# A change to a kernel

A Trainium2 kernel in raw Bass. Each change is traced through the code before it is run; then its result is given, and at the end why.

## The reference

~~~python
import numpy as np
import jax
import jax.numpy as jnp
def _softmax(x, axis=-1):
    return jax.nn.softmax(x, axis=axis)
def _gelu(x):
    return jax.nn.gelu(x, approximate=True)
def _silu(x):
    return jax.nn.silu(x)
def _sigmoid(x):
    return jax.nn.sigmoid(x)
def _layernorm(x, axis=-1, eps=1e-05):
    m = jnp.mean(x, axis=axis, keepdims=True)
    v = jnp.var(x, axis=axis, keepdims=True)
    return (x - m) / jnp.sqrt(v + eps)
def _scatter_add(tgt, idx, src, axis=0):
    return tgt.at[idx].add(src)
def _segment_sum(src, seg, n):
    return jax.ops.segment_sum(src, seg, n)
kernel_name = 'mk_seq_preln_d1_jaxref_r8_c82277'
def setup_inputs(seed: int=0):
    np.random.seed(seed)
    _w = jnp.asarray
    def _L0_attn_setup():
        import jax, jax.numpy as jnp
        import numpy as np
        D_ATT_IN = 128
        NUM_HEADS = 16
        D_Q = 64
        D_V = 64
        D_MODEL = 128
        def _trunc_normal(key, shape, std):
            return jax.random.truncated_normal(key, -3.0, 3.0, shape, dtype=jnp.float32) * std
        key = jax.random.key(seed)
        k_x, k_q, k_k, k_v, k_o = jax.random.split(key, 5)
        def init_w(k, out_f, in_f):
            s = np.sqrt(2.0 / (in_f + out_f))
            return _trunc_normal(k, (out_f, in_f), s)
        return {'in_features': jax.random.normal(k_x, (4, 256, D_ATT_IN), dtype=jnp.float32), 'w_q': init_w(k_q, NUM_HEADS * D_Q, D_ATT_IN), 'w_k': init_w(k_k, NUM_HEADS * D_Q, D_ATT_IN), 'w_v': init_w(k_v, NUM_HEADS * D_V, D_ATT_IN), 'w_o': init_w(k_o, D_MODEL, NUM_HEADS * D_V)}
    _L0_attn_in = _L0_attn_setup()
    def _L0_ffn_setup():
        import jax, jax.numpy as jnp
        import numpy as np
        E, K, D, H = (8, 2, 128, 256)
        B, S = (1, 128)
        def _grouped_swiglu(x_sorted, counts, w1, w2, w3):
            if hasattr(jax.lax, 'ragged_dot'):
                gs = counts.astype(jnp.int32)
                h = jax.nn.silu(jax.lax.ragged_dot(x_sorted, w1, gs)) * jax.lax.ragged_dot(x_sorted, w3, gs)
                return jax.lax.ragged_dot(h, w2, gs)
            pos = jnp.arange(x_sorted.shape[0])
            eid = jnp.searchsorted(jnp.cumsum(counts), pos, side='right')
            out = jnp.zeros((x_sorted.shape[0], w2.shape[-1]), x_sorted.dtype)
            for e in range(w1.shape[0]):
                xm = jnp.where((eid == e)[:, None], x_sorted, 0.0)
                he = jax.nn.silu(xm @ w1[e]) * (xm @ w3[e])
                out = out + he @ w2[e]
            return out
        key = jax.random.key(seed)
        k0, k1, k2, k3, k4 = jax.random.split(key, 5)
        sD = 1.0 / np.sqrt(D)
        sH = 1.0 / np.sqrt(H)
        return {'hidden_states': jax.random.normal(k0, (B, S, D), jnp.float32), 'gate_w': jax.random.normal(k1, (E, D), jnp.float32) * sD, 'w1': jax.random.normal(k2, (E, D, H), jnp.float32) * sD, 'w2': jax.random.normal(k3, (E, H, D), jnp.float32) * sH, 'w3': jax.random.normal(k4, (E, D, H), jnp.float32) * sD}
    _L0_ffn_in = _L0_ffn_setup()
    _d = {'L0_attn_in_features': _L0_attn_in['in_features'], 'L0_attn_w_q': _L0_attn_in['w_q'], 'L0_attn_w_k': _L0_attn_in['w_k'], 'L0_attn_w_v': _L0_attn_in['w_v'], 'L0_attn_w_o': _L0_attn_in['w_o'], 'L0_ffn_gate_w': _L0_ffn_in['gate_w'], 'L0_ffn_w1': _L0_ffn_in['w1'], 'L0_ffn_w2': _L0_ffn_in['w2'], 'L0_ffn_w3': _L0_ffn_in['w3']}
    _x0 = _d['L0_attn_in_features']
    _d['L0_attn_in_features'] = jax.random.normal(jax.random.fold_in(jax.random.key(seed), 1), (4, 1024, 128), dtype=_x0.dtype)
    del _x0
    return _d
def reference(L0_attn_in_features, L0_attn_w_q, L0_attn_w_k, L0_attn_w_v, L0_attn_w_o, L0_ffn_gate_w, L0_ffn_w1, L0_ffn_w2, L0_ffn_w3):
    def _L0_attn_ref(in_features, w_q, w_k, w_v, w_o):
        import jax, jax.numpy as jnp
        import numpy as np
        D_ATT_IN = 128
        NUM_HEADS = 16
        D_Q = 64
        D_V = 64
        D_MODEL = 128
        def _trunc_normal(key, shape, std):
            return jax.random.truncated_normal(key, -3.0, 3.0, shape, dtype=jnp.float32) * std
        q = jnp.einsum('oi,bsi->bso', w_q, in_features)
        k = jnp.einsum('oi,bsi->bso', w_k, in_features)
        v = jnp.einsum('oi,bsi->bso', w_v, in_features)
        s = in_features.shape[-2]
        scores = jnp.einsum('bqd,bkd->bqk', q, k) / jnp.sqrt(jnp.asarray(k.shape[-1], q.dtype))
        causal = jnp.tril(jnp.ones((s, s), dtype=bool))
        scores = jnp.where(causal[None, :, :], scores, -jnp.inf)
        att = jax.nn.softmax(scores, axis=-1)
        ctx = jnp.einsum('bqk,bkd->bqd', att, v)
        return jnp.einsum('oi,bsi->bso', w_o, ctx)
    def _L0_ffn_ref(hidden_states, gate_w, w1, w2, w3):
        import jax, jax.numpy as jnp
        import numpy as np
        E, K, D, H = (8, 2, 128, 256)
        B, S = (1, 128)
        def _grouped_swiglu(x_sorted, counts, w1, w2, w3):
            if hasattr(jax.lax, 'ragged_dot'):
                gs = counts.astype(jnp.int32)
                h = jax.nn.silu(jax.lax.ragged_dot(x_sorted, w1, gs)) * jax.lax.ragged_dot(x_sorted, w3, gs)
                return jax.lax.ragged_dot(h, w2, gs)
            pos = jnp.arange(x_sorted.shape[0])
            eid = jnp.searchsorted(jnp.cumsum(counts), pos, side='right')
            out = jnp.zeros((x_sorted.shape[0], w2.shape[-1]), x_sorted.dtype)
            for e in range(w1.shape[0]):
                xm = jnp.where((eid == e)[:, None], x_sorted, 0.0)
                he = jax.nn.silu(xm @ w1[e]) * (xm @ w3[e])
                out = out + he @ w2[e]
            return out
        x = hidden_states.reshape(-1, D)
        N = x.shape[0]
        scores = jax.nn.softmax(x @ gate_w.T, axis=-1)
        top_scores, sel = jax.lax.top_k(scores, K)
        sel_flat = sel.T.reshape(-1)
        scores_flat = top_scores.T.reshape(-1)
        order = jnp.argsort(sel_flat, stable=True)
        tok_sorted = order % N
        scores_sorted = scores_flat[order]
        counts = jnp.bincount(sel_flat, length=E)
        x_sorted = x[tok_sorted]
        y = _grouped_swiglu(x_sorted, counts, w1, w2, w3)
        weighted = y * scores_sorted[:, None]
        out = jnp.zeros((N, D), x.dtype).at[tok_sorted].add(weighted)
        return out.reshape(hidden_states.shape)
    x = L0_attn_in_features
    x = x + _L0_attn_ref(_layernorm(x, axis=-1), L0_attn_w_q, L0_attn_w_k, L0_attn_w_v, L0_attn_w_o)
    x = x + _L0_ffn_ref(_layernorm(x, axis=-1), L0_ffn_gate_w, L0_ffn_w1, L0_ffn_w2, L0_ffn_w3)
    return x
_drawn_inputs = setup_inputs
def setup_inputs(seed=0):
    import zlib
    import numpy as np
    out = dict(_drawn_inputs(seed))
    spreads = {}
    factors = {}
    for name, (base, spread) in spreads.items():
        noise = np.random.default_rng([zlib.crc32(name.encode()), seed]).standard_normal(out[name].shape)
        drawn = base * np.exp(spread * noise) if base else spread * noise
        out[name] = jnp.asarray(drawn.astype(out[name].dtype))
    for name, factor in factors.items():
        out[name] = (out[name] * factor).astype(out[name].dtype)
    return out
~~~

## The kernel

This version passes the check below. Parts that the changes do not touch are left out, as marked.

~~~python
from contextlib import ExitStack
import numpy as np
import concourse.bass as bass
from concourse import mybir
P = 128
B, S, D = 4, 1024, 128
E, H, K = 8, 256, 2
F_ATT = 1024
EPS = 1e-5
N_TOK = B * S
QT = S // P
N_TILES = B * QT
# ... lines 13 to 19 left out
assert sorted(ORDER) == list(range(N_TILES))
# ... lines 21 to 27 left out
ROW = D + 4
VG = D + E
COL_DEST, COL_W = D, D + 1
STRETCH = N_TOK + P
LANES = 8
OUT_LANES = 2 * LANES
MOST_TILES = (K * N_TOK + E * (P - 1)) // P
NT = MOST_TILES
LISTED = -(-NT // LANES) * LANES
SPARE = LISTED - K * N_TOK // P
HALF = 4
ROWS_HALF = K * P * sum(n for _, n in GROUPS[:HALF + 1])
# ... lines 40 to 43 left out
LEVELS = (HALF, FAR, len(GROUPS) - 1, len(GROUPS) - 1)
SEG = len(LEVELS) * E
NT1 = LISTED - NT0
assert (ROWS_HALF + E * (P - 1)) // P - NT0 <= NEAR
assert (K * P * sum(n for _, n in GROUPS[:FAR + 1]) + E * (P - 1)) // P <= LATER
assert GROUPS[-1][1] > SOWN
N_PARTS = 5
REST_AT = [8, 9, 10, 12, 14, 16, 18]
M0 = NT0 // LANES
XS_ROWS = E * STRETCH + SPARE * P
YB_ROWS = K * N_TOK + (E + SPARE) * P
MASK = -3.0e38
IN_RANGE = "counts add up to K * N_TOK, and the expert number of a list entry is clamped to E - 1"
WIDE = H // P * D
SET = 2 * H
LIST0 = 4
RING, AHEAD = 4, 3
LEAD, LAG = 4, 3
FIN = 4
SOW_LAG = 5
STORED = (K * P * (N_TILES - SOWN) + E * (P - 1)) // P
BY_PE = NT - STORED
NF = N_TILES // FIN
ZF = 8
CHUNKS = [(0, 2), (4, 4), (6, 4), (12, 4), (14, 4), (20, 4), (22, 4), (28, 2)]
N_EARLY, N_LATER = 5, 7
FETCH_AT = [66, 67, 68, 69, 70]
N_SOON, ADD_AT = 3, [59, 61, 63]
REST_OF = (STORED // OUT_LANES, STORED % OUT_LANES)
def pieces(c):
    a, apart = CHUNKS[c]
    return [(a, FIN)] if apart == 2 and c < NF - 1 else [(a, 2), (a + apart, 2)]
assert all(sorted(ORDER[c * FIN:(c + 1) * FIN]) == [n + i for n, z in pieces(c) for i in range(z)] for c in range(NF))
XT_LEAD, TV_LEAD, S_LEAD = 3, 2, 1
STAT1_GROUP, STAT1_EARLY = 4, 12
WARM, WARM_ON = 5, 8
NORM1_LEAD, NORM1_BY_DVE = 4, 8
PV_LAG, X1_LAG, NORM2_LAG = 1, 2, 3
ROUTE_LAG, RANK_LAG, WEIGH_LAG = 2, 3, 4
def build(nc, x, w_q, w_k, w_v, w_o, gate_w, w1, w2, w3, out):
    f32, bf16, f16 = mybir.dt.float32, mybir.dt.bfloat16, mybir.dt.float16
    i32, u32 = mybir.dt.int32, mybir.dt.uint32
    ALU, ACT, AX = mybir.AluOpType, mybir.ActivationFunctionType, mybir.AxisListType
    ds = bass.ds
    xs = nc.dram_tensor("expert_rows", (XS_ROWS, ROW), f32, kind="Internal").ap()
    yb = nc.dram_tensor("choice_rows", (YB_ROWS, D), f32, kind="Internal").ap()
    ctx = ExitStack()
    with ctx:
        def sb(name, shape, dt=f32):
            return ctx.enter_context(nc.sbuf_tensor(name, shape, dt))
        def pb(name):
            return ctx.enter_context(nc.psum_tensor(name, [P, 512], f32))
        def sem(name):
            return ctx.enter_context(nc.semaphore(name))
        X = sb("X", [P, N_TILES, VG])
# ... lines 99 to 103 left out
        gw_sb, gwc = sb("gw_sb", [E, D]), sb("gwc", [E, D])
# ... lines 105 to 108 left out
        before = sb("before", [P, P], f16)
# ... lines 110 to 113 left out
        dests = sb("dests", [P, N_TILES, K])
        xn = sb("xn", [P, 4, D])
# ... lines 116 to 131 left out
        rows = sb("rows", [P, ROWS_RING, K, ROW])
# ... lines 133 to 135 left out
        hot = sb("hot", [P, N_TILES, K, E], f16)
        counted = sb("counted", [P, NG + 1, 1 + MOST, E], f16)
        picked = sb("picked", [P, 2, MOST, K, E])
        slots = sb("slots", [P, N_TILES, K], u32)
# ... lines 140 to 151 left out
        padrows = sb("padrows", [P, E + SPARE, ROW])
# ... lines 153 to 155 left out
        ysb, ycol = sb("ysb", [P, OUT_LANES, D]), sb("ycol", [P, OUT_LANES, COL_W + 1 - COL_DEST])
# ... lines 157 to 159 left out
        yf = TLf[:, 0:ZF * K * FIN * D].rearrange("p (z k i d) -> p z k i d", z=ZF, k=K, i=FIN)
        assert ZF >= NF
# ... lines 162 to 164 left out
        x_head, x_next, x_mid, x_tail, x_far = sem("x_head"), sem("x_next"), sem("x_mid"), sem("x_tail"), sem("x_far")
        wqk_lo_in, wqk_hi_in, wv_in, wo_in, gw_in, w_in = sem("wqk_lo_in"), sem("wqk_hi_in"), sem("wv_in"), sem("wo_in"), sem("gw_in"), sem("w_in")
        const0, ident_rdy, consts, pads_rdy = sem("const0"), sem("ident_rdy"), sem("consts"), sem("pads_rdy")
        A_mm, woT_mm, M_mm, gwT_mm = sem("A_mm"), sem("woT_mm"), sem("M_mm"), sem("gwT_mm")
        A_rdy, M_rdy, gwT_rdy = sem("A_rdy"), sem("M_rdy"), sem("gwT_rdy")
        gsum_rdy, gmean_rdy, gwc_rdy = sem("gsum_rdy"), sem("gmean_rdy"), sem("gwc_rdy")
        MT_mm, MT_rdy, MG_mm, MG_rdy = sem("MT_mm"), sem("MT_rdy"), sem("MG_mm"), sem("MG_rdy")
        xg_rdy = sem("xg_rdy")
        sd1_rdy, nmr1_rdy, dtop_rdy = sem("sd1_rdy"), sem("nmr1_rdy"), sem("dtop_rdy")
        woT_lo_rdy, woT_hi_rdy = sem("woT_lo_rdy"), sem("woT_hi_rdy")
        bn1_rdy, mv1_rdy, ve1_rdy, rstd1_rdy = sem("bn1_rdy"), sem("mv1_rdy"), sem("ve1_rdy"), sem("rstd1_rdy")
        bn2_rdy, mv2_rdy, ve2_rdy, rstd2_rdy = sem("bn2_rdy"), sem("mv2_rdy"), sem("ve2_rdy"), sem("rstd2_rdy")
        xn_rdy, xx_mm, xx_ev, tl_mm, tl_ev = sem("xn_rdy"), sem("xx_mm"), sem("xx_ev"), sem("tl_mm"), sem("tl_ev")
        s_mm, max_rdy, p_rdy = sem("s_mm"), sem("max_rdy"), sem("p_rdy")
        pt_mm, pt_ev, pv_mm, rinv_rdy, x1_rdy = sem("pt_mm"), sem("pt_ev"), sem("pv_mm"), sem("rinv_rdy"), sem("x1_rdy")
        x2_rdy, top_rdy, topi_rdy = sem("x2_rdy"), sem("top_rdy"), sem("topi_rdy")
        dlog_rdy, elog_rdy, hot_rdy, chosen_rdy = sem("dlog_rdy"), sem("elog_rdy"), sem("hot_rdy"), sem("chosen_rdy")
        seen_rdy, rank_mm, place_rdy = sem("seen_rdy"), sem("rank_mm"), sem("place_rdy")
        esum_rdy, einv_rdy, row_rdy = sem("esum_rdy"), sem("einv_rdy"), sem("row_rdy")
        scattered = [sem(f"scattered{gr}") for gr in range(NG)]
        held = sem("held")
        listing, list_rdy, pad0_rdy, padded = sem("listing"), sem("list_rdy"), sem("pad0_rdy"), sem("padded")
        xt_in = [sem(f"xt_in{j}") for j in range(LANES)]
        y_out = [sem(f"y_out{q}") for q in range(OUT_LANES)]
        head_mm, step_mm, xT_rdy, sil_rdy, g_rdy = (
            sem("head_mm"), sem("step_mm"), sem("xT_rdy"), sem("sil_rdy"), sem("g_rdy"))
        ycol_rdy = sem("ycol_rdy")
        Wt_rdy, y_rdy = sem("Wt_rdy"), sem("y_rdy")
        y_zero, low_rdy, lowf_rdy, pick_rdy, sown_mm = (
            sem("y_zero"), sem("low_rdy"), sem("lowf_rdy"), sem("pick_rdy"), sem("sown_mm"))
        sum2, last0, last1 = sem("sum2"), sem("last0"), sem("last1")
        assert NF - N_EARLY == LAG
        yf_in = [sem(f"yf_in{j}") for j in range(ZF)]
        sum0, sum1, out_done = sem("sum0"), sem("sum1"), sem("out_done")
        N_DESTS = 2 + (NF - 2) // 2
        N_CONST, N_PADS, M_TILES = 6, 11 + K * N_DESTS, LISTED // LANES
        ov = out.rearrange("b (i p) d -> p (b i) d", p=P)
        def is_tile(u):
            return 0 <= u < N_TILES
        def blocks(u):
            return token_tile(u) % QT + 1
        def first_key(u):
            return token_tile(u) // QT * QT
        def chunks(u):
            return sum(-(-blocks(v) // 4) for v in range(u))
        def token_tile(u):
            return ORDER[u]
        def group_at(s, lag):
            return next((gr for gr, (a, n) in enumerate(GROUPS) if a + n - 1 + lag == s), None)
        def wait(eng, semaphore, count):
            if count > 0:
                eng.wait_ge(semaphore, count)
        def has_xx(s):
            return is_tile(s + XT_LEAD)
        def has_tl(s):
            return is_tile(s + TV_LEAD)
        def n_xx(s):
            return sum(has_xx(z) for z in range(-XT_LEAD, s + 1))
        def n_tl(s):
            return sum(has_tl(z) for z in range(-TV_LEAD, s + 1))
# ... lines 225 to 227 left out
        assert not any(wide(u) and u % 2 for u in range(N_TILES - XT_LEAD))
# ... lines 229 to 231 left out
        assert RANK_LAG <= LANES
        assert BY_PE <= len(pick) and STORED // OUT_LANES == (NT - 1) // OUT_LANES
        LAST = NF - 1
        yv = yb[0:K * N_TOK, :].rearrange("(k c p i) d -> p k c i d", k=K, c=NF, i=FIN)
# ... lines 236 to 240 left out
        LAST_TURN = NT - LEAD
        ACC = [bank[7], bank[6]]
        def sown_at(i):
            return (ACC[0], 0) if i < SOWN - 2 else (ACC[1], (i - SOWN + 2) * D)
# ... lines 245 to 250 left out
        assert pair_bank(LAST_TURN - 1) == 6 and pair_bank(LAST_TURN - 2) == 7 and STORED >= LAST_TURN - LAG
        assert all(pair_before(t) == t - RING for t in range(LANES, LAST_TURN + 1))
        def stores_in(eng, t0, t1):
            for q in range(OUT_LANES):
                if len(range(q, t1, OUT_LANES)) > len(range(q, t0, OUT_LANES)):
                    eng.wait_ge(y_out[q], 16 * len(range(q, t1, OUT_LANES)))
        def fetch_last(eng, k):
            eng.dma_start(yf[:, LAST, k, :, :], yv[:, k, LAST, :, :]).then_inc(yf_in[LAST], 16)
        def write_last(eng, h):
            n, z = pieces(LAST)[h]
            eng.wait_ge(last1, h + 1)
            eng.dma_start(ov[:, n:n + z, :], X[:, n:n + z, 0:D]).then_inc(out_done, 16)
        block = ctx.enter_context(nc.Block())
        @block.sync
        def _(sp):
            xv = x.rearrange("b (i p) d -> p b i d", p=P)
            Xv = X[:, :, 0:D].rearrange("p (b i) d -> p b i d", b=B)
            sp.dma_start(wo_sb, w_o).then_inc(wo_in, 16)
            H2 = HALF_QT // 2
            sp.dma_start(Xv[:, 0, 0:HALF_QT, :], xv[:, 0, 0:HALF_QT, :]).then_inc(x_head, 16)
            sp.dma_start(wv_sb, w_v.rearrange("(p c) i -> p c i", p=P)).then_inc(wv_in, 16)
            wqv, wkv = (w.rearrange("(p c) i -> p c i", p=P) for w in (w_q, w_k))
            for c, arrived in ((0, wqk_lo_in), (FC // 2, wqk_hi_in)):
                sp.dma_start(wq_sb[:, c:c + FC // 2, :], wqv[:, c:c + FC // 2, :]).then_inc(arrived, 16)
                sp.dma_start(wk_sb[:, c:c + FC // 2, :], wkv[:, c:c + FC // 2, :]).then_inc(arrived, 16)
            for i, arrived in ((0, x_next), (H2, x_mid)):
                for b, j in ((0, HALF_QT + i), (1, i)):
                    sp.dma_start(Xv[:, b, j:j + H2, :], xv[:, b, j:j + H2, :]).then_inc(arrived, 16)
            sp.dma_start(Xv[:, 1, HALF_QT:, :], xv[:, 1, HALF_QT:, :]).then_inc(x_tail, 16)
            sp.dma_start(Xv[:, 2, :, :], xv[:, 2, :, :]).then_inc(x_tail, 16)
            sp.dma_start(Xv[:, 3, :, :], xv[:, 3, :, :]).then_inc(x_far, 16)
            for half, w in enumerate((w1, w3)):
                sp.dma_start(We[:, :, half * H:(half + 1) * H], w.rearrange("e p h -> p e h")).then_inc(w_in, 16)
            sp.dma_start(w2_sb[:, :].rearrange("p (e d) -> p e d", d=D),
                         w2.rearrange("e (t p) d -> p (e t) d", p=P)).then_inc(w_in, 16)
            sp.wait_ge(pads_rdy, N_PADS)
            sp.dma_start(xs[E * STRETCH:XS_ROWS, :].rearrange("(j p) c -> p j c", p=P),
                         padrows[:, E:, :]).then_inc(padded, 16)
            for k in range(K):
                sp.dma_start(yv[:, k, LAST, :, :], padrows[:, 0:FIN, 0:D]).then_inc(y_zero, 16)
            def load(m, pads=(), between=False):
                _, firsts = nc.values_load_multi_w_load_instructions(
                    row0[0:1, ds(m * LANES, LANES)], engines=[sp.engine], min_val=0, max_val=XS_ROWS - P,
                    skip_runtime_bounds_check_because=IN_RANGE)
                for j, r in enumerate(firsts):
                    if isinstance(m, int) and m * LANES + j >= NT:
                        break
                    if not isinstance(m, int) or m >= 1:
                        sp.wait_ge(ycol_rdy, m * LANES + j - LANES + 1)
                    sp.dma_start(xt[:, j, :], xs[ds(r, P), :]).then_inc(xt_in[j], 16)
                    for e in range(j, len(pads), LANES):
                        sp.dma_start(xs[ds(pads[e], P), :], padrows[:, e, :]).then_inc(padded, 16)
                    if between:
                        after_load(m * LANES + j)
            def rows_of(groups):
                for gr in groups:
                    sp.wait_ge(scattered[gr], 16 * K * GROUPS[gr][1])
            rows_of(range(HALF + 1))
            sp.wait_ge(list_rdy, 1)
            load(0)
            with sp.Fori(1, M0 - 1) as m:
                load(m)
            sp.wait_ge(pad0_rdy, 1)
            _, starts = nc.values_load_multi_w_load_instructions(
                pad0[0:1, :], engines=[sp.engine], min_val=0, max_val=XS_ROWS - P,
                skip_runtime_bounds_check_because=IN_RANGE)
            load(M0 - 1, starts)
            rows_of(range(HALF + 1, NG))
            sp.wait_ge(padded, 16 * (E + 1))
            sp.wait_ge(list_rdy, 2)
            def fetch(c):
                for k in range(K):
                    sp.dma_start(yf[:, c, k, :, :], yv[:, k, c, :, :]).then_inc(yf_in[c], 16)
            def write(c):
                sp.wait_ge(sum1, c + 1)
                for n, z in pieces(c):
                    sp.dma_start(ov[:, n:n + z, :], X[:, n:n + z, 0:D]).then_inc(out_done, 16)
            def after_load(t):
                if t == FETCH_AT[0]:
                    for q in range(OUT_LANES):
                        sp.wait_ge(y_out[q], 16 * len(range(q, NT0 + NEAR, OUT_LANES)))
                if t in FETCH_AT:
                    fetch(FETCH_AT.index(t))
            with sp.Fori(M0, FETCH_AT[0] // LANES) as m:
# ... lines 335 to 337 left out
            for c in range(N_SOON):
                write(c)
            stores_in(sp, 0, LATER)
            for c in range(N_EARLY, LAST):
                fetch(c)
            stores_in(sp, LATER, STORED)
            fetch_last(sp, 0)
            write_last(sp, 0)
            sp.wait_ge(out_done, 16 * sum(len(pieces(c)) for c in range(NF)))
        @block.gpsimd
        def _(pool):
# ... lines 349 to 361 left out
            def pad_constants():
                nc.gpsimd.memset(padrows[:, :, :], 0.0).then_inc(const0, 1)
                pool.wait_ge(const0, 2)
                nc.gpsimd.iota(padrows[:, :, COL_DEST].bitcast(u32), [[P, E + SPARE]], base=K * N_TOK,
# ... lines 366 to 378 left out
            def routing_constants():
                for k in range(K):
                    D_ = dests[:, :, k].bitcast(u32)
                    for c in (0, NF - 1):
                        n = CHUNKS[c][0]
                        nc.gpsimd.iota(D_[:, n:n + FIN], [[1, FIN]], base=k * N_TOK + c * FIN * P,
                                       channel_multiplier=FIN).then_inc(pads_rdy, 1)
                    for c in range(1, NF - 1, 2):
                        n = CHUNKS[c][0]
                        nc.gpsimd.iota(D_[:, n:n + 2 * FIN].rearrange("p (h c j) -> p h c j", h=2, c=2),
                                       [[2, 2], [FIN * P, 2], [1, 2]], base=k * N_TOK + c * FIN * P,
                                       channel_multiplier=FIN).then_inc(pads_rdy, 1)
# ... lines 391 to 394 left out
                nc.gpsimd.iota(place_of_tok[:, :, :], [[1, SOWN], [FIN, P]], base=LAST * FIN * P + FIN - SOWN, channel_multiplier=0,
                               allow_small_or_imprecise_dtypes=True).then_inc(pads_rdy, 1)
                nc.gpsimd.iota(iotat[:, :], [[1, LISTED]], base=0, channel_multiplier=0,
                               allow_small_or_imprecise_dtypes=True).then_inc(pads_rdy, 1)
                nc.gpsimd.memset(zeros[:, :], 0.0).then_inc(pads_rdy, 1)
                nc.gpsimd.memset(cum[:, :], 0.0).then_inc(pads_rdy, 1)
                nc.gpsimd.memset(taken[:, :], 0.0).then_inc(pads_rdy, 1)
                nc.gpsimd.memset(base[:, :], 0.0).then_inc(pads_rdy, 1)
                nc.gpsimd.memset(wcol[:, 0:LIST0].bitcast(f32), 0.0).then_inc(pads_rdy, 1)
                nc.gpsimd.memset(rows[:, :, :, D:ROW], 0.0).then_inc(pads_rdy, 1)
            def scatter(gr, u, k):
                if (u, k) == (GROUPS[gr][0], 0):
                    pool.wait_ge(row_rdy, gr + 1)
                nc.gpsimd.indirect_dma_start(
                    xs, bass.IndirectOffsetOnAxis(ap=slots[:, u, k:k + 1], axis=0),
                    rows[:, u % ROWS_RING, k, :], None).then_inc(scattered[gr], 16)
            def store(r, q):
                pool.wait_ge(y_rdy, r * OUT_LANES + q + 1)
                if not isinstance(r, int):
                    pool.sem_inc(held, 1)
                    pool.wait_ge(step_mm, r * OUT_LANES + q + 2 + LAG)
# ... lines 416 to 422 stand in the diff
            rstd_1(0)
            routing_constants()
            for u0 in range(STAT1_GROUP, STAT1_EARLY, STAT1_GROUP):
                rstd_1(u0)
            def await_rows(gr):
                a, n = GROUPS[gr]
                waiting.extend((gr, v, k) for v in range(a, a + n) for k in range(K))
            for s in range(N_TILES):
                u = s + STAT1_EARLY
                if is_tile(u) and u % STAT1_GROUP == STAT1_GROUP - 1:
                    rstd_1(u - STAT1_GROUP + 1)
                if waiting and (not wide(s) or s >= LAST_WIDE):
                    pool.wait_ge(xx_ev, n_xx(s))
                    scatter(*waiting.pop(0))
                if is_tile(s - X1_LAG):
                    rstd_2(s - X1_LAG)
                if group_at(s, WEIGH_LAG) is not None:
                    await_rows(group_at(s, WEIGH_LAG))
                if waiting:
                    pool.wait_ge(pt_ev, chunks(s + 1))
                    scatter(*waiting.pop(0))
                if waiting and is_tile(s + 1) and not wide(s):
                    pool.wait_ge(p_rdy, s + 2)
                    scatter(*waiting.pop(0))
            rstd_2(N_TILES - X1_LAG)
            scatter(*waiting.pop(0))
            rstd_2(N_TILES - 1)
            def after_tile(n):
                pool.wait_ge(step_mm, 1 + DMAS[0] * n // DMAS[1])
            turn = len(waiting)
            await_rows(NG - 1)
            for n in range(turn):
                after_tile(n)
                scatter(*waiting.pop(0))
            stored = 0
            for n in range(turn, turn + len(waiting) + NT0):
                after_tile(n)
                if (n - turn) % 5 in (0, 2) and waiting:
                    scatter(*waiting.pop(0))
                elif stored < NT0:
                    if stored == 0:
                        pool.wait_ge(y_zero, 16 * K)
                    store(stored // OUT_LANES, stored % OUT_LANES)
                    stored += 1
            with pool.Fori(NT0 // OUT_LANES, REST_OF[0] - 1) as r:
                for q in range(OUT_LANES):
                    store(r, q)
            for t in range((REST_OF[0] - 1) * OUT_LANES, STORED):
                store(t // OUT_LANES, t % OUT_LANES)
        @block.tensor
        def _(pe):
            mm = nc.tensor.matmul
            def transposes(s):
                wait(pe, xx_ev, n_xx(s - 1))
                u = s + XT_LEAD
                pe.wait_ge(xn_rdy, u + 1)
                nc.tensor.transpose(pX[:, 0:P], xn[:, u % 4, :], identf[:, :]).then_inc(xx_mm, 1)
            def scores(u):
                if wide(u) and u % 2:
                    pe.wait_ge(xx_ev, N_TILES)
                k0, w = first_key(u), blocks(u) * P
                mm(pS[u % 2][:, w - P:w], identb[:, :], maskb[:, :], start=True, stop=True)
                pe.wait_ge(tl_ev, n_tl(u - TV_LEAD))
# ... lines 486 to 514 left out
            def ranks(gr):
# ... lines 516 to 529 left out
                assert STRETCH % P == 0
# ... lines 531 to 535 left out
            def weigh(u):
                pe.wait_ge(pt_ev, chunks(u + 1))
                if u < N_TILES - 1:
                    wait(pe, x1_rdy, u)
# ... lines 540 to 543 left out
            def sow(t):
# ... lines 545 to 547 left out
                for i in range(SOWN):
                    a, at = sown_at(i)
                    o = mm(a[:, at:at + D], pick[n][:, i * P:(i + 1) * P], ysb[:, t % OUT_LANES, :],
# ... lines 551 to 588 left out
            def turn_head(h):
                for n in range(2):
                    pe.wait_ge(xt_in[2 * h + n], 16)
                    i = nc.tensor.transpose(bank[h][:, n * P:(n + 1) * P], xt[:, 2 * h + n, 0:D], identf[:, :])
                i.then_inc(head_mm, 1)
            def up(m, j):
# ... lines 595 to 597 left out
                if isinstance(m, int) and t == RING - 1:
                    pe.wait_ge(x1_rdy, N_TILES)
# ... lines 600 to 602 left out
            def pair(m, j, w):
# ... lines 604 to 606 left out
                if static and used is None:
                    pe.wait_ge(*((xT_rdy, 2 * t + 2) if t < 2 else (x1_rdy, N_TILES - 1) if b is pO else (place_rdy, NG)))
                elif static and used < LAG:
                    pe.wait_ge(xT_rdy, used + LEAD + 1)
                else:
                    pe.wait_ge(y_rdy, used - LAG + 1)
                if not static or t < LAST_TURN:
                    n = (j + LEAD) % LANES
                    pe.wait_ge(xt_in[n], 16 * (m + (j + LEAD) // LANES + 1))
                    i = nc.tensor.transpose(b[:, 0:P], xt[:, n, 0:D], identf[:, :])
                if not static or t >= LAG:
                    pe.wait_ge(g_rdy, t - LAG + 1)
                    for c in range(H // P):
                        i = mm(b[:, P:P + D], g[:, (j - LAG) % RING, c * P:(c + 1) * P], w2_sb[:, ds(w + c * D, D)],
# ... lines 621 to 627 left out
            def step(m, j, w):
# ... lines 629 to 633 left out
                pair(m, j, w[LIST0 + j - LAG])
# ... lines 635 to 676 left out
            for j in range(NT - (M_TILES - 1) * LANES):
                step(M_TILES - 1, j, w)
            for t in range(NT - LAG, NT):
                pair(*divmod(t + LAG, LANES), w[LIST0 + t % LANES])
                if t - 2 >= STORED:
                    sow(t - 2)
            sow(NT - 2)
            sow(NT - 1)
        @block.scalar
        def _(act):
# ... lines 687 to 691 left out
            def norm1(u):
                act.wait_ge(nmr1_rdy, (u - NORM1_BY_DVE) // STAT1_GROUP + 1)
                wait(act, xx_mm, n_xx(u - 4 - XT_LEAD) if u >= 4 else 0)
                copy(xn[:, u % 4, :], X[:, token_tile(u), 0:D], ACT.Identity, bias=nmr1[:, u:u + 1],
                     scale=rstd1[:, u:u + 1]).then_inc(xn_rdy, 1)
            def out_tl(s):
# ... lines 698 to 701 left out
                copy(X[:, token_tile(u), D:], projected(s)[:, P + VG:P + VG + E], ACT.Copy, scale=sd1[:, u:u + 1]).then_inc(xg_rdy, 1)
# ... lines 703 to 727 left out
            for s in range(-XT_LEAD, LAST_SLOT + 1):
# ... lines 729 to 736 left out
                if s >= N_TILES:
                    stage(*divmod(s - N_TILES + AHEAD, LANES), w[s - N_TILES + AHEAD])
# ... lines 739 to 776 left out
            last = NT - (M_TILES - 1) * LANES
# ... lines 778 to 783 left out
            for c in range(N_SOON, N_LATER):
                act.wait_ge(sum1, c + 1)
                for n, z in pieces(c):
                    act.dma_start(ov[:, n:n + z, :], X[:, n:n + z, 0:D]).then_inc(out_done, 16)
            write_last(act, 1)
        @block.vector
        def _(dve):
            v = nc.vector
            def stats1(u):
                v.bn_stats(bn1[:, u, :], X[:, token_tile(u), 0:D]).then_inc(bn1_rdy, 1)
# ... lines 794 to 796 left out
            def variance1(u0):
                t = slice(u0, u0 + STAT1_GROUP)
                dve.wait_ge(mv1_rdy, u0 + STAT1_GROUP)
                v.tensor_scalar(ve1[:, t], mv1[:, t, 1], EPS, None, ALU.add).then_inc(ve1_rdy, 1)
            def norm1(u):
                dve.wait_ge(rstd1_rdy, u // STAT1_GROUP + 1)
                wait(dve, xx_mm, n_xx(u - 4 - XT_LEAD) if u >= 4 else 0)
                v.tensor_scalar(xn[:, u % 4, :], X[:, token_tile(u), 0:D], mv1[:, u, 0:1], rstd1[:, u:u + 1],
# ... lines 805 to 814 left out
            def maximum(u):
                dve.wait_ge(s_mm, u + 1)
                v.tensor_reduce(negmax[:, u:u + 1], pS[u % 2][:, 0:blocks(u) * P], AX.X, ALU.max,
# ... lines 818 to 821 left out
            def attend(u):
# ... lines 823 to 825 left out
                v.scalar_tensor_tensor(out=X[:, token_tile(u), :], in0=weighed(u), scalar=rinv[:, u:u + 1],
                                       in1=X[:, token_tile(u), :], op0=ALU.mult, op1=ALU.add).then_inc(x1_rdy, 1)
            def stats2(u):
                dve.wait_ge(x1_rdy, u + 1)
                v.bn_stats(bn2[:, u, :], X[:, token_tile(u), 0:D]).then_inc(bn2_rdy, 1)
# ... lines 831 to 833 left out
            def variance2(u):
                dve.wait_ge(mv2_rdy, u + 1)
                v.tensor_scalar(ve2[:, u:u + 1], mv2[:, u, 1:2], EPS, None, ALU.add).then_inc(ve2_rdy, 1)
            def norm2(u):
                dve.wait_ge(rstd2_rdy, u + 1)
                gr = GROUPS_OF.get(u - ROWS_RING)
                if gr is not None and u - ROWS_RING == GROUPS[gr][0]:
                    dve.wait_ge(scattered[gr], 16 * K * GROUPS[gr][1])
                v.tensor_scalar(rows[:, u % ROWS_RING, :, 0:D],
                                X[:, token_tile(u):token_tile(u) + 1, 0:D].to_broadcast([P, K, D]),
                                mv2[:, u, 0:1], rstd2[:, u:u + 1], ALU.subtract, ALU.mult).then_inc(x2_rdy, 1)
            def top_values(u):
                dve.wait_ge(x1_rdy, u + 1)
                v.max(top[:, u, :], X[:, token_tile(u), D:]).then_inc(top_rdy, 1)
            def top_experts(u):
                dve.wait_ge(top_rdy, u + 1)
                v.max_index(topi[:, u, :], top[:, u, :], X[:, token_tile(u), D:]).then_inc(topi_rdy, 1)
            def route(gr):
# ... lines 852 to 854 left out
                v.tensor_tensor(hot[:, t, :, :], topi[:, t, 0:K].unsqueeze(3).to_broadcast([P, n, K, E]),
                                iota8[:, :].unsqueeze(1).unsqueeze(1).to_broadcast([P, n, K, E]),
# ... lines 857 to 860 left out
                v.tensor_tensor(counted[:, gr, 1:1 + n, :], hot[:, t, 0, :], hot[:, t, 1, :], ALU.add).then_inc(chosen_rdy, 1)
                wait(dve, seen_rdy, gr)
                dve.wait_ge(chosen_rdy, gr + 1)
                with nc.allow_low_precision("whole numbers of at most 295, exact in float16"):
                    v.tensor_reduce(counted[:, gr + 1, 0, :], counted[:, gr, 0:1 + n, :].rearrange("p a e -> p e a"), AX.X,
                                    ALU.add).then_inc(seen_rdy, 1)
# ... lines 867 to 873 left out
            def places(gr):
                a, n = GROUPS[gr]
                dve.wait_ge(rank_mm, gr + 1)
                if gr in LEVELS:
                    link(v.tensor_tensor(cnt[:, NL - 1 if gr == NG - 1 else LEVELS.index(gr), :],
# ... lines 879 to 882 left out
                v.tensor_tensor(picked[:, gr % 2, 0:n, :, :], hot[:, a:a + n, :, :],
                                RANKS[:, 0:n * E].rearrange("p (a e) -> p a e", a=n).unsqueeze(2).to_broadcast([P, n, K, E]),
                                ALU.mult).then_inc(place_rdy, 1)
            def place_rows(gr):
# ... lines 887 to 894 left out
                with nc.allow_low_precision("row numbers, exact in float32"):
                    v.tensor_reduce(slots[:, t, :], picked[:, gr % 2, 0:n, :, :], AX.X, ALU.add)
            def weigh_rows(gr):
# ... lines 898 to 901 left out
                v.tensor_reduce(esum[:, t], elog[:, t, :], AX.X, ALU.add).then_inc(esum_rdy, 1)
# ... lines 903 to 905 left out
                v.tensor_tensor(rows[:, r, :, COL_W], elog[:, t, 0:K], einv[:, t].unsqueeze(2).to_broadcast([P, n, K]),
# ... lines 907 to 912 left out
            def whole_tiles(l, above):
                link(v.tensor_scalar(cnti[:, 0:l + 1, :], cnt[:, 0:l + 1, :], float(above), None, ALU.add))
# ... lines 915 to 929 left out
            def experts_of(t, segments):
                n, m = t.stop - t.start, len(segments)
                v.tensor_reduce(e_of[:, t], past[:, 0:n * m].rearrange("p (t e) -> p t e", e=m), AX.X, ALU.add)
            def jumped(t, segments):
                n, m = t.stop - t.start, len(segments)
                link(v.tensor_reduce(s_of[:, t], pasts[:, 0:n * m].rearrange("p (t e) -> p t e", e=m), AX.X, ALU.add))
            def places_of(t, first):
# ... lines 937 to 939 left out
                link(v.scalar_tensor_tensor(out=i_of[:, t], in0=s_of[:, t], scalar=first[:, 0:1],
                                            in1=iotat[:, 0:n], op0=ALU.add, op1=ALU.add))
                link(v.tensor_scalar(r_of[:, t], i_of[:, t], float(P), None, ALU.mult))
                v.scalar_tensor_tensor(out=row0[:, t], in0=e_of[:, t], scalar=float(STRETCH), in1=r_of[:, t],
                                       op0=ALU.mult, op1=ALU.add).then_inc(list_rdy, 1)
            def list_full(part):
# ... lines 946 to 948 left out
                elif part == 1:
                    link(v.tensor_tensor_scan(cum[:, 1:E + 1], ntf[:, 0, :], zeros[:, 0:E], 0.0, ALU.add, ALU.add))
# ... lines 951 to 961 left out
            def list_rest(part):
                t, segments = slice(NT0, LISTED), range(SEG)
                if part == 0:
                    v.tensor_tensor(pad0[:, :], cnt[:, NL - 1, :], stretch0[0:1, :], ALU.add).then_inc(pad0_rdy, 1)
                    whole_tiles(NL - 1, P - 1)
                elif part == 1:
# ... lines 968 to 970 left out
                    link(v.tensor_tensor_scan(cum[:, 1:], new[:, :], zeros[:, :], 0.0, ALU.add, ALU.add))
# ... lines 972 to 979 left out
                else:
                    for n in range(1, NL):
                        link(v.scalar_tensor_tensor(
                            out=e_of[:, t], in0=past[:, :].rearrange("p (t e) -> p t e", e=SEG)[:, :, n * E - 1],
                            scalar=float(-E), in1=e_of[:, t], op0=ALU.mult, op1=ALU.add))
# ... lines 985 to 989 left out
            def keep_places(r, q):
                if not isinstance(r, int) or r >= 1:
                    dve.wait_ge(y_out[q], 16 * r)
                v.tensor_copy(ycol[:, q, :], xt[:, q % LANES, COL_DEST:COL_W + 1]).then_inc(ycol_rdy, 1)
            def out_pair(r, q):
                t = r * OUT_LANES + q
                b = bank[pair_bank(t if isinstance(r, int) else OUT_LANES + q % RING)]
                dve.wait_ge(step_mm, t + 1)
                if not isinstance(r, int) or t < LAST_TURN:
                    v.tensor_copy(xT[:, (q + LEAD) % RING, :], b[:, 0:P]).then_inc(xT_rdy, 1)
                    keep_places(r + (q + LEAD) // OUT_LANES, (q + LEAD) % OUT_LANES)
                if not isinstance(r, int) or t >= LAG:
                    n = (q - LAG) % OUT_LANES
                    v.tensor_scalar(ysb[:, n, :], b[:, P:P + D], ycol[:, n, 1:2], None, ALU.mult).then_inc(y_rdy, 1)
# ... lines 1004 to 1007 left out
            def low_places():
                q = STORED % OUT_LANES
                dve.wait_ge(ycol_rdy, NT)
                v.tensor_scalar(lowi[:, :], ycol[:, q:q + BY_PE, 0].bitcast(u32), N_TOK - 1, None,
# ... lines 1012 to 1019 left out
            def tile_step(r, q):
                def of(q):
                    return r * (OUT_LANES // LANES) + q // LANES, q % LANES
                out_pair(r, q)
# ... lines 1024 to 1031 left out
            v.tensor_reduce(gsum[:, :], gw_sb[:, :], AX.X, ALU.add).then_inc(gsum_rdy, 1)
            dve.wait_ge(gsum_rdy, 1)
            v.tensor_scalar(gmean[:, :], gsum[:, :], 1.0 / D, None, ALU.mult).then_inc(gmean_rdy, 1)
# ... lines 1035 to 1053 left out
            for s in range(0, N_TILES):
# ... lines 1055 to 1105 left out
                part = s - (GROUPS[HALF][0] + GROUPS[HALF][1] - 1 + RANK_LAG)
# ... lines 1107 to 1119 left out
                for n in range(2):
                    keep_places(0, 2 * h + n)
            norm2(u - 2)
            top_values(u - 1)
            top_experts(u - 1)
            end_of(u)
            top_values(u)
            top_experts(u)
            route(gr)
            tile_step(0, 0)
            norm2(u - 1)
            tile_step(0, 1)
            norm2(u)
            spread(gr)
            tile_step(0, 2)
            places(gr)
            place_rows(gr)
            tile_step(0, 3)
            weigh_rows(gr)
            for j in range(4, LANES):
                tile_step(0, j)
            pairs = X[:, :, 0:D].rearrange("p (n t) d -> p n t d", t=2)
            def add_choice(c, k):
                a, apart = CHUNKS[c]
                Xc = pairs[:, a // 2:a // 2 + apart // 2 + 1:apart // 2, :, :]
                if k == 0:
                    dve.wait_ge(yf_in[c], 16 * K)
                else:
                    dve.wait_ge(sum0, c + 1)
                v.tensor_tensor(Xc, Xc, yf[:, c, k, :, :].rearrange("p (n t) d -> p n t d", t=2),
                                ALU.add).then_inc([sum0, sum1][k], 1)
            for t in range(LANES, OUT_LANES + LAG):
                tile_step(0, t)
                if t in REST_AT:
                    list_rest(REST_AT.index(t))
            with dve.Fori(1, (NT0 + NEAR) // OUT_LANES) as r:
                for q in range(LAG, OUT_LANES + LAG):
                    tile_step(r, q)
            for t in range(NT0 + NEAR + LAG, NT):
                tile_step(t // OUT_LANES, t % OUT_LANES)
                for k in range(K):
                    if t - k in ADD_AT:
                        add_choice(ADD_AT.index(t - k), k)
                if t == NT - LEAD - 1:
                    low_places()
                for n in range(2):
                    if STORED <= STORED + 2 * (t - NT + LEAD) + n < NT:
                        picks(STORED + 2 * (t - NT + LEAD) + n)
            out_pair(*divmod(NT, OUT_LANES))
            add_choice(N_SOON, 0)
            out_pair(*divmod(NT + 1, OUT_LANES))
            add_choice(N_SOON, 1)
            out_pair(*divmod(NT + 2, OUT_LANES))
            for c in range(N_SOON + 1, LAST):
                for k in range(K):
                    add_choice(c, k)
            n1 = N_TILES - SOWN
            dve.wait_ge(sown_mm, 1)
            for i in range(SOWN - 2):
                v.tensor_tensor(X[:, n1 + i, 0:D], X[:, n1 + i, 0:D], ACC[0][:, i * D:(i + 1) * D],
                                ALU.add).then_inc(sum2, 1)
            v.tensor_tensor(X[:, N_TILES - 2:, 0:D], X[:, N_TILES - 2:, 0:D],
                            ACC[1][:, 0:2 * D].rearrange("p (n d) -> p n d", d=D), ALU.add).then_inc(sum2, 1)
            dve.wait_ge(yf_in[LAST], 16 * K)
            for h, (n, z) in enumerate(pieces(LAST)):
                at = n - CHUNKS[LAST][0]
                dve.wait_ge(sum2, min(SOWN - 2, 1) if h == 0 else SOWN - 1)
                v.tensor_tensor(X[:, n:n + z, 0:D], X[:, n:n + z, 0:D], yf[:, LAST, 0, at:at + z, :],
                                ALU.add).then_inc(last0, 1)
                dve.wait_ge(last0, h + 1)
                v.tensor_tensor(X[:, n:n + z, 0:D], X[:, n:n + z, 0:D], yf[:, LAST, 1, at:at + z, :],
                                ALU.add).then_inc(last1, 1)
_INS = ["L0_attn_in_features", "L0_attn_w_q", "L0_attn_w_k", "L0_attn_w_v", "L0_attn_w_o",
        "L0_ffn_gate_w", "L0_ffn_w1", "L0_ffn_w2", "L0_ffn_w3"]
_OUT = (B, S, D)
def kernel(**inputs):
    import concourse.bacc as bacc
# ... lines 1197 to 1207 left out
~~~

## The check

Each version is built for the chip and then run in the instruction-level simulator with its race detector on. The run must end, and the outputs must be finite and agree with the reference within bounds. A version can fail by a data race, a semaphore race, a deadlock, NaN or inf, wrong values, a read of memory that it has not written, or a refusal by the build. The simulator fills memory that was never written with NaN and refuses most reads of bytes that still belong to an earlier tile.

## Change 1, to the kernel above

~~~diff
--- before.py
+++ after.py
@@ -416,7 +416,7 @@
                     pool.sem_inc(held, 1)
                 nc.gpsimd.indirect_dma_start(
                     yb, bass.IndirectOffsetOnAxis(ap=ycol[:, q, 0:1].bitcast(u32), axis=0),
-                    ysb[:, q, :], None).then_inc(y_out[q], 16)
+                    ysb[:, q, :], None, compute_op=ALU.add).then_inc(y_out[q], 16)
             waiting = []
             pad_constants()
             mask_constants()
~~~

### Trace

1. There is one hunk, in `store(r, q)` on the gpsimd queue. The indirect scatter of `ysb[:, q, :]` (128 rows of 128 f32) into DRAM `yb`, at rows named by `ycol[:, q, 0:1]`, gains `compute_op=ALU.add`. Its semaphore `y_out[q]` and increment of 16 stay. No buffer, bank, shape or index changes; the destination becomes an operand that is read as well as written.

2. Is the new operand legal for its issuer? It is issued by `nc.gpsimd.indirect_dma_start`. The Trainium skill's DMA page ties per-element accumulate to the software path from GpSimd, and this is that queue. Source and `yb` are both f32, so there is no cast. `ALU` is bound at the top of `build`, an enclosing scope of `pool`. Whether this builder method refuses the keyword cannot be read from the printed lines; nothing printed makes it illegal.

3. Do the waits in front of the store still cover its source? `pool.wait_ge(y_rdy, r * OUT_LANES + q + 1)`: for r=0, q=0 this waits for 1, for r=0, q=15 for 16, and for r=2, q=3 for 36. The DVE increments `y_rdy` on the `tensor_scalar` that writes `ysb[:, n, :]`. The row numbers come from `keep_places`, which waits `y_out[q] >= 16 * r` before rewriting slot q. The count per store is still 16, so `stores_in` and `after_load` totals hold. The source side closes.

4. Can one row be named twice, so that an accumulate loses or doubles an addend? Each (token, choice) pair has its own row below K * N_TOK = 8192. Padding rows carry numbers from `iota(padrows[:, :, COL_DEST]...)` with base K * N_TOK and a free step of P. That iota's last argument is on a left-out line, so padding uniqueness is not fully readable here. Padding rows are not in `yv`, so real sums do not depend on it.

5. What does the destination hold before the first add? `yb` is `nc.dram_tensor("choice_rows", (YB_ROWS, D), f32, kind="Internal")`: no input feeds it. The printed writes into it are the store itself and `sp.dma_start(yv[:, k, LAST, :, :], padrows[:, 0:FIN, 0:D]).then_inc(y_zero, 16)`, for k=0 and k=1.

6. Size of that zeroing: N_TILES = 4 * 8 = 32, NF = 32 / 4 = 8, LAST = 7. The view is `(k c p i) d` with k=2, c=8, p=128, i=4, so each (k, c) block has 512 rows. Block c=7 is rows 3584 to 4095 for k=0 and 7680 to 8191 for k=1: 1024 of 8192 rows. Rows 0 to 3583 and 4096 to 7679, 7168 in all, receive no zero from it. The padding rows from 8192 up receive none either.

7. Why is only that chunk zeroed? Its last SOWN tiles are added from PSUM through `sow`, while `fetch_last` still reads the whole chunk. The other chunks relied on the scatter overwriting every row. So the zeroing is not a general initialisation of `yb`.

8. Is the zeroed part ordered before the first store? `if stored == 0: pool.wait_ge(y_zero, 16 * K)` waits for 32, the full count of both DMAs, and the queue issues stores after that wait. For chunk 7 the add goes onto 0.0 and equals the plain write.

9. First trip, t=0: the tile holds the first expert's rows from the early token groups. `routing_constants` sets their destinations with `base=k * N_TOK + c * FIN * P` for c from 0 upward, mostly outside c=7. The accumulate reads such a row, for example one in 0 to 511, which nothing has written. The check fills that memory with NaN, and NaN + y = NaN goes back into `yb`.

10. Does it reach the output? `fetch(0)` loads `yv[:, k, 0]` into `yf[:, 0]`. `add_choice(0, 0)` adds it to `X`, and `write(0)` sends it to `ov`. The same holds for chunks 1 to 6. No printed line masks it.

11. Could a race come before? Fetches wait on `y_out` totals as before and stores name distinct token rows, so the reads added here meet no unordered writer of the same token row. Nothing in the waits changes, so no new cycle appears.

12. Weighing: the accumulate onto unwritten rows is certain on every schedule and begins with the first store. The underlying cause is a read of unwritten DRAM; since that memory is filled with NaN rather than refused, the expected symptom is NaN in the DMA result and in seven of eight output chunks. A report as an unwritten read is the nearest alternative.

Verdict before the run: it produces NaN or inf (chance of passing: 4 in 100).

### Result

The version produced NaN or inf.

~~~text
NonfiniteError: choice_rows has 65536 nan elements, 100%
~~~

## Trying a fix

Steps 5 to 10 found this fault. The 65536 NaN elements of `choice_rows`, 100%, match one 512-row by 128-column block read by `fetch`. The accumulate here needs zeros under every row that is fetched; zeroing all of `yb` behind `y_zero` also covers the padding rows and keeps `compute_op=ALU.add`.

~~~diff
--- before.py
+++ after.py
@@ -287,6 +287,7 @@
             sp.dma_start(xs[E * STRETCH:XS_ROWS, :].rearrange("(j p) c -> p j c", p=P),
                          padrows[:, E:, :]).then_inc(padded, 16)
-            for k in range(K):
-                sp.dma_start(yv[:, k, LAST, :, :], padrows[:, 0:FIN, 0:D]).then_inc(y_zero, 16)
+            for a in range(0, YB_ROWS, (E + SPARE) * P):
+                sp.dma_start(yb[a:a + (E + SPARE) * P, :].rearrange("(p j) d -> p j d", p=P),
+                             padrows[:, :, 0:D]).then_inc(y_zero, 16)
             def load(m, pads=(), between=False):
                 _, firsts = nc.values_load_multi_w_load_instructions(
@@ -462,5 +463,5 @@
                 elif stored < NT0:
                     if stored == 0:
-                        pool.wait_ge(y_zero, 16 * K)
+                        pool.wait_ge(y_zero, 16 * (YB_ROWS // ((E + SPARE) * P)))
                     store(stored // OUT_LANES, stored % OUT_LANES)
                     stored += 1
~~~

SPARE is 8, so `padrows` covers 2048 rows and YB_ROWS is 10240: five DMAs cover `yb` exactly, and the pool waits for 80 before its first store. Fetches follow the stores through `y_out`. Every add then starts at 0.0. The remaining risk is a race report on the accumulate's new reads, or a repeated padding row, which the NaN could have hidden; distinct rows make that unlikely. Chance of passing: 86 in 100.

The patched version passed the check.

The pass confirms that zeroing every row of `yb` before the first store removes the NaN; the patched version was not run on a chip. The patch cures the fault and keeps the accumulate whole. It adds DRAM writes, since five DMAs now zero 10240 rows where two zeroed 1024, and the first store waits for 80 on `y_zero` instead of 32. The zeros under the padding rows from 8192 up serve no fetched row, and no run tested them alone.

## Why change 1 failed

The deciding rule is that an accumulate reads its destination. The Trainium skill's DMA page says the accumulate reads the destination and writes it later. Before the change, plain overwriting protected each fetched row outside chunk `LAST`, and the zeroing protected that chunk. A chip would be harmed too: the sum would take in whatever the DRAM held (not run).

The trace in hindsight. The forecast was right. Step 6 decided it: 1024 of 8192 choice rows zeroed, 7168 not, recounted and correct. Steps 9 and 10 follow the NaN from there. The message shows it in `choice_rows`; that it would reach the output rests on the trace. The result settles step 2's doubt: the build took the keyword. It also settles step 12's alternative: the accumulate onto unwritten rows was not refused as an unwritten read, and NaN was reported, likely at the fetch. Step 4 rested on a left-out `iota` argument for the padding rows; since no fetch reads those rows, agreement of the outputs does not show that they are distinct. Step 9's placing of the first tile outside chunk 7 is an inference about list order.

To carry over. When a scatter store is turned from overwrite to accumulate, check that every row that is later read has been given its starting value, and that this write is ordered before the first store that adds to the row.
